# A change to a kernel

A Trainium2 kernel in raw Bass. Each change is traced through the code before it is run; then its result is given, and at the end why.

## The inputs

From the reference program:

~~~python
kernel_name = 'mk_gnn_resnorm_d4_gnn_r16_839b92'
~~~

The reference program's inputs, by name, type and shape:

~~~text
x: float32 [6250, 256]
src: int32 [106250]
dst: int32 [106250]
edge_weight: float32 [106250]
L0_gnn_w_self: float32 [256, 256]
L0_gnn_w_neigh: float32 [256, 256]
L1_gnn_W1: float32 [3, 256, 256]
L1_gnn_b1: float32 [3, 256]
L1_gnn_W2: float32 [3, 256, 256]
L1_gnn_b2: float32 [3, 256]
L1_gnn_eps: float32 [3]
L1_gnn_gamma: float32 [3, 256]
L1_gnn_beta: float32 [3, 256]
L2_gnn_W_gc: float32 [256, 256]
L2_gnn_b_gc: float32 [256]
L2_gnn_W_res: float32 [256, 256]
L2_gnn_b_res: float32 [256]
L2_gnn_Wg: float32 [256, 64]
L2_gnn_bg: float32 [64]
L2_gnn_w1: float32 [64, 256, 512]
L2_gnn_b1: float32 [64, 512]
L2_gnn_w2: float32 [64, 512, 256]
L2_gnn_b2: float32 [64, 256]
L2_gnn_gamma: float32 [256]
L2_gnn_beta: float32 [256]
L3_gnn_weight: float32 [256, 256]
L3_gnn_learnable_diag: float32 [256]
L3_gnn_bias: float32 [256]
~~~

## The kernel

This version passes the check below. Parts that the changes do not touch are left out, as marked.

~~~python
import itertools
import concourse.bass as bass
from concourse import mybir
from contextlib import ExitStack
N = 6250
E = 106250
D = 256
P = 128
NT = -(-N // P)
LAST = N - (NT - 1) * P
NPAD = NT * P
QT = 4
# ... lines 13 to 19 left out
NCH = (-(-((E + (P - 1) * NT) // P) // HALF) | 1) * HALF
# ... lines 21 to 24 left out
PASSES = 6
# ... lines 26 to 37 left out
def general(nc, ctx, a, out, PS):
# ... lines 39 to 44 left out
    def sem(name):
        s = ctx.enter_context(nc.semaphore(f"general_{name}"))
        numbers.append(s.num)
        return s
# ... lines 49 to 55 left out
    X = sb("X", NT * D)
    Hb = sb("Hb", NT * D)
    ACC = sb("ACC", NT * D)
    ring = sb("ring", 4 * QW)
    pick = sb("pick", 2 * QW)
    REC = sb("REC", NCH * 4)
# ... lines 62 to 92 left out
    def bank(b, w=512, off=0):
        return PS[:, b * 512 + off:b * 512 + off + w]
    Z = ring[:, 0:2 * QW]
# ... lines 96 to 167 left out
    s_ys = [sem(f"expert_outputs{j}_stored") for j in range(MB)]
# ... lines 169 to 212 left out
    class Steps:
        def __init__(self, e, s):
            self.e, self.s, self.at, self.n, self.alone = e, s, 0, 0, False
        def link(self, ins):
            ins.then_inc(self.s, 1)
            self.at = self.at + 1
            self.n += 1
            wait(self.e, self.s, self.at) if self.alone else self.e.wait_ge(self.s, self.at)
            self.alone = False
# ... lines 222 to 225 left out
        def sync(self):
            self.e.wait_ge(self.s, self.at)
# ... lines 228 to 235 left out
        last = NT - (NQ - 1) * QT
# ... lines 237 to 254 left out
    def at(buf, c, w=1):
# ... lines 256 to 361 left out
    def expert_scalar(act, S, normalise):
# ... lines 363 to 389 left out
        for q, nt, _ in groups(act):
            normalise("bn", q, nt, part(X, q, nt)).then_inc(s_fin, 1)
    def expert_vector(dve, V, statistics):
# ... lines 393 to 407 left out
        v.tensor_tensor(RT[:, 0:NT], second, best, ALU.subtract).then_inc(s_gap, 1)
# ... lines 409 to 472 left out
        for q, nt, _ in groups(dve):
            acc = tiles(part(ACC, q, nt), nt)
            v.tensor_tensor(acc, acc, vec(3, nt), ALU.subtract).then_inc(s_cen, 1)
# ... lines 476 to 490 left out
    def general_sp(sp):
# ... lines 492 to 527 left out
        sp.dma_start(X[0:LAST, (NT - 1) * D:NT * D], a["x"][(NT - 1) * P:N, :]).then_inc(s_x, 16)
# ... lines 529 to 581 left out
        for j in range(2):
            sp.wait_ge(s_win[j], 16 * ROUND * sum(LOTS) // 2)
# ... lines 584 to 593 left out
    def general_pool(pool):
# ... lines 595 to 623 left out
        def lot_round(k, i):
            r = i * 2 + sum(LOTS[:k])
            for b in range(2):
                if not (fixed(r) and r == 0):
                    wait(pool, s_win[b], (i + sum(LOTS[:k]) // 2) * (16 * ROUND))
                src = pend[:, (r + b) * W:(r + b + 1) * W] if fixed(r) else pend[:, DS((r + b) * W, W)]
                pool.dma_start(LOT[:, b * W:(b + 1) * W], src).then_inc(s_lot[b], 16)
            for b in range(2):
                wait(pool, s_lot[b], (i + sum(LOTS[:k]) // 2) * 16 + 16)
# ... lines 633 to 817 left out
    def general_act(act):
        S = Steps(act, s_act)
# ... lines 820 to 895 left out
        def late(k, q, nt):
            if k in (0, 5):
                normalise(k, q, nt, part(X, q, nt)).then_inc(s_fin, 1)
# ... lines 899 to 931 left out
    def general_dve(dve):
        V = Steps(dve, s_dve)
# ... lines 934 to 936 left out
        v.memset(X[:, (NT - 1) * D:NT * D], 0.0).then_inc(s_clean, 1)
# ... lines 938 to 1002 left out
        A = Steps(dve, s_sorta)
# ... lines 1004 to 1081 left out
        def consume(k, q, nt):
            dve.wait_ge(s_mm, q + NQ * k + 1)
            if k == 4:
# ... lines 1085 to 1087 left out
                v.tensor_copy(at(Hb, q * (QT * NE), nt * NE), bank(6, nt * NE)).then_inc(s_lgc, 1)
# ... lines 1089 to 1174 left out
GT = WT // GC
# ... lines 1176 to 1183 left out
DENSE_PASSES = (1, 2, 3, 4)
# ... lines 1185 to 1188 left out
HELD_IN = {1: DENSE, 2: sorted(DENSE + LATE), 3: sorted(DENSE + LATE), 4: sorted(DENSE + LATE4)}
STORED_AT = {t: i for i, t in enumerate(DENSE + LATE)}
NS = len(STORED_AT)
DBASE = [sum(len(HELD_IN[j]) for j in DENSE_PASSES if j < k) for k in range(PASSES)]
SPARSE = [[t for t in range(NT) if t not in (HELD_IN[k] if k in DENSE_PASSES else WEIGHTED[k])] for k in range(PASSES)]
GROUPS = [GT * len(SPARSE[k]) for k in range(PASSES)]
GBASE = [sum(GROUPS[:k]) for k in range(PASSES + 1)]
DSTEPS = {k: GT * (len(SPARSE[k]) - 2) for k in DENSE_PASSES}
# ... lines 1197 to 1205 left out
BINNED = [(0, t) for t in DENSE] + [(1 if j < SORTED1 else 3, t) for j, t in enumerate(SORT_LATER)]
BIN_AT = [APART * i for i in range(ND)] + [3 + SORT_APART[1] * i for i in range(SORTED1)] + [3 + SORT_APART[3] * i for i in range(NT - ND - SORTED1)]
BUILT = [(0, t) for t in DENSE] + [(1, t) for t in LATE] + [(5, t) for t in WEIGHTED[5]]
# ... lines 1209 to 1223 left out
HEAD_AT = [x for x, n in enumerate(HEAD_PACE) for _ in range(n)]
assert len(HEAD_AT) == HEAD
AW = max(b - a for a, b in zip(QB, QB[1:])) * P // 4
XB = sorted({b for a, e in zip(QB, QB[1:]) for b in (a, (a + e + 1) // 2)} | {NT})
XN = len(XB) - 1
XA = 3
XW = max(b - a for a, b in zip(XB, XB[1:])) * P
RP = 2 * D
HST = RP + 2
PL = NT * HST
HNB = 3
LASTP = 2
PLANE_AT = [0, D]
RBG = -(-NT // 3)
# ... lines 1238 to 1244 left out
OFFSETS = [dict(Z=1, T=2, L=3, A=4, F=5, Q=6, F2=7, N=8, R=9, S=10)] + \
    [dict(O=-1, Z=1, T=2, H=3, L=4, F=5, Q=6, F2=7, R=8, S=9)] * 2 + \
    [dict(O=-1, Z=1, T=2, H=3, L=4, X=4, F=5, Q=6, F2=7, Q2=8, F3=9, N=9, R=10, S=11)] + \
    [dict(O=-1, Z=1, T=2, L=4, F=5, GT=6, G=8, LG=9), dict(Z=1, T=2, L=3, F=4, Q=5, F2=6, N=7)]
STEPS = [GROUPS[k] + max(9, *OFFSETS[k].values()) for k in range(PASSES)]
def dense_step(k, b):
    return (b - HEAD) * DSTEPS[k] // (len(HELD_IN[k]) * NT - HEAD) if b >= HEAD else -1
def widened_at(k, e):
    i, x = divmod(e, XN)
# ... lines 1254 to 1257 left out
def freed_at(k, q):
    i, n = divmod(q, QN)
    return widened_at(k, i * XN + max(x for x in range(XN) if XB[x] < QB[n + 1]))
def _sequence(k):
    due = [(GT * j + GT - 1, 1, q, "sparse", j) for j, q in enumerate(SPARSE[k])]
    if k in DENSE_PASSES:
        due += [(dense_step(k, (i + 1) * NT - 1), 0, q, "dense", i) for i, q in enumerate(HELD_IN[k])]
        ends, step = [], 0
        while due:
            ready = [d for d in due if d[0] <= step]
            if ready and (not ends or step >= ends[-1][0] + 2):
                first = min(ready, key=lambda d: (d[0] + 2 * d[1], d[1]))
                assert step <= first[0] + 2 - (first[1] == 0)
                due.remove(first)
                ends.append((step, *first[2:]))
# ... lines 1273 to 1275 left out
    for i, q in enumerate(WEIGHTED[k]):
        last = BUILD_AT[BUILT.index((k, q))] + LASTB[k]
        ends.append((last + (2 - last) % GT, q, "weighted", i))
    assert len({e for e, *_ in ends}) == NT
    return sorted(ends)
SEQ = [_sequence(k) for k in range(PASSES)]
PLACE = [{tile: p for p, (_, tile, _, _) in enumerate(seq)} for seq in SEQ]
EVENTS = [{} for _ in range(PASSES)]
for _k in range(PASSES):
    for _p, (_e, _t, _, _) in enumerate(SEQ[_k]):
        for _name, _o in OFFSETS[_k].items():
            EVENTS[_k].setdefault(_e + _o, []).append((_name, _p))
IN_ORDER = [next((t for t in range(NT) if PLACE[4][t] > p), NT) for p in range(NT)]
RANKED = [0]
while RANKED[-1] < NT:
    _p = len(RANKED) - 1
    RANKED.append(min(RANKED[-1] + 3, IN_ORDER[min(_p, NT) - 1] if _p else 0))
ROUNDS = len(RANKED) - 1
# ... lines 1294 to 1304 stand in the diff
FIN_5 = FIN_BN + NQ
LN_BN = 5 * NT
LN_5 = LN_BN + NQ
FIRST_ROWS = 30
HCH = 18
NHG = NCH // HCH
assert NHG * HCH == NCH
ONES_AT = {4 + 2 * h: h for h in range(NHG)}
COUNT_AT = {g + 2: h for g, h in ONES_AT.items()}
assert max(COUNT_AT) < GROUPS[2]
WIDEN = {}
REFILL = {}
for _k in DENSE_PASSES:
    for _e in range(len(HELD_IN[_k]) * XN):
        WIDEN.setdefault(widened_at(_k, _e), []).append((_k, _e))
    for _q in range(QA, len(HELD_IN[_k]) * QN):
        REFILL.setdefault(freed_at(_k, _q - QA), []).append((_k, _q))
def gnn(nc, a, out):
# ... lines 1323 to 1327 left out
    with ctx:
# ... lines 1329 to 1337 left out
        def sem(name):
            return fast.enter_context(nc.semaphore(name))
# ... lines 1340 to 1346 left out
        planes = [dram(f"planes{k}", (NPAD, RP)) if k in DENSE_PASSES else None for k in range(PASSES)]
# ... lines 1348 to 1352 left out
        HH = sb("HH", 3 * NT * D)
        ACC, Hb, X = (HH[:, n * NT * D:(n + 1) * NT * D] for n in range(3))
        ring = sb("ring", 4 * QW)
        pick = sb("pick", 2 * QW + 64)
        more = sb("more", RING * GC * (HST + P) - 4 * QW - 2 * QW - 64)
        def rounded(name, at, cols):
            return nc.alloc_sbuf_tensor_at(name, [P, cols], f32r, offset=base + 4 * at)
        WIDE_AT = -(-PL // 8) * 8
        BB = -(-(WIDE_AT + XA * XW) // 8) * 8
        PLANES = rounded("plane_rows", 0, PL)
        WIDE = rounded("wide_blocks", WIDE_AT, XA * XW)
        SLOTR = rounded("slot_rows", 3 * NT * D, RING * GC * HST)
        PICKR = rounded("slot_picks", 3 * NT * D + RING * GC * HST, RING * GC * P)
        REC = sb("REC", NCH * 4)
# ... lines 1367 to 1369 left out
        assert nc.sbuf_base == wv_at + 4 * WBUF * D
        TZ = sb("TZ", D)
# ... lines 1372 to 1374 left out
        HN = sb("HN", HNB * RP)
# ... lines 1376 to 1408 left out
        NEED = TZ[:, P:P + MCR].bitcast(i32)
        assert MC + 2 * MCR + NE <= 2 * D
        nchb, trii, onesl, real = TM1[:, 0:P], TM1[:, P:2 * P], TZ[:, 0:P], tri[:, LAST:LAST + 1]
# ... lines 1412 to 1446 left out
        s_fe = [sem(f"features{j}_stored") for j in range(2)]
        s_xf = sem("features_loaded")
        s_as = [sem(f"dense_tile{j}_stored") for j in range(2)]
        s_al = [sem(f"dense_part{j}_loaded") for j in range(QA)]
        s_ax = sem("dense_parts_widened")
        s_dq = sem("dense_parts_done")
        s_rl = [sem(f"plane_rows{j}_loaded") for j in range(3)]
        s_low = sem("low_parts_made")
        s_hn = [sem(f"new_rows{j}_stored") for j in range(HNB)]
        s_pl = [sem(f"new_planes{j}_stored") for j in range(HNB)]
        s_pp = [pool_sem(f"last_planes{j}_stored") for j in range(HNB)]
        s_hs = [sem(f"own_rows{j}_loaded") for j in range(2)]
        s_acc = [sem(f"second_outputs{j}_loaded") for j in range(len(ACC_PARTS) - 1)]
        s_pick = sem("pick_groups_built")
# ... lines 1461 to 1502 left out
        s_ys = [sem(f"expert_outputs{j}_stored") for j in range(MB)]
# ... lines 1504 to 1515 left out
        def bank(b, w=512, off=0):
            return PS[:, b * 512 + off:b * 512 + off + w]
        R = REC[:, 0:NCH * 3].bitcast(i32).rearrange("p (t f j) -> p t f j", t=NT, f=3)
# ... lines 1519 to 1522 left out
        def plane(n, t, w=D):
            return PLANES[:, t * HST + PLANE_AT[n]:t * HST + PLANE_AT[n] + w]
        PLANES3 = PLANES.rearrange("p (t d) -> p t d", t=NT)
        SLOT3 = SLOTR.rearrange("p (j d) -> p j d", d=HST)
        AB_AT = 3 * NT * D - QA * AW
# ... lines 1528 to 1536 stand in the diff
            v = HH[:, HB + n * EW:HB + (n + 1) * EW]
            return v.bitcast(dt) if dt != f32 else v
        HB = BB + 2 * NT * BC + 8 * WT + 3 * WT + OHW + NT + WT * BC * 5 // 2 + 2 * WT * WT + 8 * BC
        assert WT * (NT + WT) <= WT * BC * 5 // 2 + WT * WT
        SRCI, OHI = ecols(0, i32), ecols(2, i32)
        SHI, SLO = ecols(1), ecols(0)
        assert HB + 3 * EW <= AB_AT
        spot, limit = [0], [PL]
        def scratch(cols, dt=f32):
            v = HH[:, spot[0]:spot[0] + cols]
            spot[0] += cols
            assert spot[0] <= limit[0]
# ... lines 1549 to 1558 left out
        assert spot[0] <= NT * D
# ... lines 1560 to 1562 left out
        X0 = HH[:, spot[0]:spot[0] + NT * D]
        X0_AT = spot[0]
        assert X0_AT + NT * D <= PL
# ... lines 1566 to 1574 left out
        BS = [scratch(WT), scratch(WT), bank(7, WT, 256)] + [scratch(WT) for _ in range(6)]
# ... lines 1576 to 1593 left out
        ENDS = HH[:, S0 + NCH * 4:S0 + NCH * 4 + 8].bitcast(i32)
        ENDH = HH[:, S0 + NCH * 4 + 8:S0 + NCH * 4 + 16]
        GE = HH[:, S0 + NCH * 4 + 16:S0 + NCH * 4 + 16 + ENDB * NT].rearrange("p (b t) -> p b t", b=ENDB)
        PADW = 173
        PADT = [HH[:, S0 + NCH * 4 + 512 + n * PADW:S0 + NCH * 4 + 512 + (n + 1) * PADW].bitcast(i32) for n in range(2)]
        GROW = HH[:, S0 + NCH * 4 + 1024:S0 + NCH * 4 + 1024 + P].bitcast(i32)
        GLT = HH[:, S0 + NCH * 4 + 1024 + P:S0 + NCH * 4 + 1024 + 2 * P]
        RIDX = HH[:, S0 + NCH * 4 + 1536:S0 + NCH * 4 + 1537].bitcast(u32)
        LIM = HH[:, S0 + NCH * 4 + 1537:S0 + NCH * 4 + 1538]
        SLOT = ring[:, 0:SLOTS * RS].rearrange("p (j d) -> p j d", d=RS)
        def slot_row(k, slot, lo, w):
            if k in DENSE_PASSES:
                return SLOTR[:, slot * HST + lo:slot * HST + lo + w]
# ... lines 1607 to 1639 left out
        B5L = HH[:, 0:2 * NT * BC]
# ... lines 1641 to 1654 left out
        assert spot[0] <= NCH
        OWN5 = HH[:, BB + 2 * NT * BC + NCH:BB + 2 * NT * BC + NCH + NT * BC]
# ... lines 1657 to 1664 left out
        class Steps:
            def __init__(self, e, s):
                self.e, self.s, self.at, self.n, self.alone = e, s, 0, 0, False
            def link(self, ins):
                ins.then_inc(self.s, 1)
                self.at = self.at + 1
                self.n += 1
                wait(self.e, self.s, self.at) if self.alone else self.e.wait_ge(self.s, self.at)
                self.alone = False
            def loop(self, start, end, per):
                base, n = self.at, self.n
                with self.e.Fori(start, end) as i:
                    self.at = (i - start) * per + base if per else base
                    yield i
                assert self.n - n == per, (self.n - n, per)
                self.at = base + (end - start) * per
# ... lines 1681 to 1687 left out
        def at(buf, c, w=1):
# ... lines 1689 to 1695 left out
        def part(buf, q, nt):
            return at(buf, q * QW, nt * D)
        def tile(buf, q):
            return buf[:, q * D:(q + 1) * D]
# ... lines 1700 to 1708 left out
        def w_count(k):
            return 16 * sum(W_DMAS[:k + 1])
# ... lines 1711 to 1716 left out
        def sparse_before(k):
            return sum(len(SPARSE[j]) for j in range(k))
# ... lines 1719 to 1722 left out
            return j, GATHERED[j][1]
        def operands_before(k, t):
            return nth(k, PLACE[k][t]) + 1
# ... lines 1726 to 1732 stand in the diff
            return m % NT >= NT - LASTP
        def wait_planes(e, m, at=range(HNB)):
            for j in at:
                late = sum(by_pool(n) for n in range(j, m, HNB))
                early = len(range(j, m, HNB)) - late
                if early:
# ... lines 1739 to 1744 stand in the diff
            return (k - 1) * NT + q
        def fin_count(k, q):
            return (FIN_5 if k == 5 else k * NT) + q
# ... lines 1748 to 1751 left out
        def small(at, k, p):
            return SM[:, at + nth(k, p) % 2:at + nth(k, p) % 2 + 1]
# ... lines 1754 to 1757 left out
        def lanes_at(g):
            free = range(DSTEPS[4], STEPS[4])
            made = 0
            for step in free:
                known = 2 * max([RANKED[p + 1] for p in range(NT) if SEQ[4][p][0] + OFFSETS[4]["LG"] < step] + [0])
# ... lines 1763 to 1767 left out
        def total(k, p, w=D):
            _, q, kind, i = SEQ[k][p]
            if kind == "dense":
                n = DBASE[k] + i
                return bank(5 + n % 2, w), s_dq, XN * (n + 1)
# ... lines 1773 to 1776 left out
        def tile_at(k, p):
            return SEQ[k][p][1]
        def events(k, g):
            return sorted(EVENTS[k].get(g, []), key=lambda e: (e[1], OFFSETS[k][e[0]]))
# ... lines 1781 to 1784 left out
        def build_step(k, g):
            return [(u, g - BUILD_AT[u]) for u, (of, _) in enumerate(BUILT) if of == k and 0 <= g - BUILD_AT[u] <= LASTB[k]]
        def weighted(u):
            return SUMMED.index(BUILT[u]) if BUILT[u] in SUMMED else None
        def pair_at(u, pos):
            own = BUILT[u][1] // 4
            return ([m for m in range(NB - 1) if m != own] + [NB - 1, own])[pos]
# ... lines 1792 to 1809 left out
        def x_tile(k, t):
            return tile(X0 if k == 0 else X, t)
        def hidden_bank(k, b):
            return bank(2, P, D + b * P) if k == 1 else bank(3, P, b * P)
        def layer_bank(k):
            return 4 if k in DENSE_PASSES else 2
        def bins_of(m):
            return [b for b in range(4 * m, 4 * m + 4) if b < NT]
        def weighted_pairs(f):
            return sum(weighted(n // NB) is not None for n in range(max(f, 0)))
        def bin_step(k, g):
            return [(b, SHORT.get(g - BIN_AT[b], -1) if k == 0 else g - BIN_AT[b])
                    for b, (of, _) in enumerate(BINNED) if of == k and 0 <= g - BIN_AT[b] <= 11]
# ... lines 1823 to 1829 stand in the diff
            found = []
            for n in sorted(numbers):
                if found and found[-1][1] == n:
                    found[-1][1] = n + 1
                else:
                    found.append([n, n + 1])
            return [range(lo, hi) for lo, hi in found]
# ... lines 1837 to 1842 left out
        def _(sp):
            sp.wait_ge(s_clean, 1)
            for f, name in enumerate(("dst", "src", "edge_weight")):
# ... lines 1846 to 1855 left out
            def weights(k):
# ... lines 1857 to 1864 left out
                elif k <= 3:
# ... lines 1866 to 1873 left out
                elif k == 4:
# ... lines 1875 to 1887 left out
            for d0 in range(0, NT, 7):
                starts = load_values(sp, STI, d0, 7, FLEN - CAPT)
                for d in range(d0, d0 + 7):
                    if d >= 4:
                        sp.wait_ge(s_r[d % 4], 16 * (d // 4))
                    sp.dma_start(R[:, d], frows[:, DS(starts[d - d0], CAPT)].rearrange("f (p j) -> p f j", p=P)).then_inc(s_r[d % 4], 16)
# ... lines 1894 to 1907 left out
            def store_row(k, p):
                q = tile_at(k, p)
                rows = slice(q * P, (q + 1) * P)
                m = new_row(k, p)
                if k == 4:
                    sp.wait_ge(s_u, nth(4, p) + 1)
                    sp.dma_start(x2_dram[rows, :], new_row_at(m)).then_inc(s_hn[m % HNB], 16)
# ... lines 1915 to 1918 left out
            def store_features(p):
                q = tile_at(3, p)
                sp.wait_ge(s_fin, fin_count(3, p) + 1)
                sp.dma_start(feats_dram[q * P:(q + 1) * P, :], FE[p % 2]).then_inc(s_fe[p % 2], 16)
            def load_first(p):
                q = tile_at(3, p)
                if p >= 3:
                    sp.wait_ge(s_var, ln_count(3, p - 3, 1))
                sp.dma_start(XR[p % 3], planes[1][q * P:(q + 1) * P, 0:D]).then_inc(s_xr[p % 3], 16)
            def store_planes(k, p):
                q = tile_at(k, p)
                m = new_row(k, p)
                if by_pool(m):
                    return
                sp.wait_ge(s_low, m + 1)
                sp.dma_start(planes[k + 1][q * P:(q + 1) * P, :], new_row_at(m, RP)).then_inc(s_pl[m % HNB], 16)
            def load_own(k, p):
                q = tile_at(k, p)
# ... lines 1937 to 1939 left out
            def widened_of(q):
                return sum(b < QB[q + 1] for b in XB[:-1])
            def load_quarter(k, a):
                i, q = divmod(a, QN)
                n = DBASE[k] * QN + a
                if n >= QA:
                    sp.wait_ge(s_ax, XN * ((n - QA) // QN) + widened_of((n - QA) % QN))
# ... lines 1947 to 1952 left out
            def load_rows(k, r):
                n = rebuilt(k, r)
# ... lines 1955 to 1959 left out
                if r == 0 and k > 1:
                    sp.wait_ge(s_dq, XN * DBASE[k])
                if k == 1:
                    over = [q for q in range(NT) if X0_AT + q * D < (3 * r + 3) * HST and X0_AT + (q + 1) * D > 3 * r * HST]
                    if over:
# ... lines 1965 to 1973 stand in the diff
                if k == 4:
                    for j in range(2):
                        sp.wait_ge(s_fe[j], 16 * len(range(j, NT, 2)))
                if k == 2:
                    sp.wait_ge(s_clean, 4)
                    sp.dma_start(SRCI[0:EP, 0:EC], a["src"].rearrange("(p c) -> p c", c=EC)).then_inc(s_in, 16)
                if k == 3:
                    sp.wait_ge(s_hist, NHG)
                for g in range(STEPS[k]):
                    if k < 4 and g == (GROUPS[0] - 8 if k == 0 else DSTEPS[k]):
# ... lines 1984 to 1998 left out
                    for name, p in events(k, g):
                        if name == "O" and k == 4:
                            load_own(k, p)
                        if name == "X":
# ... lines 2003 to 2007 left out
                        if name == "S":
                            store_planes(k, p)
                    if k < 4 and g + 2 in REBUILD[k + 1]:
                        load_rows(k + 1, REBUILD[k + 1][g + 2])
                    if k == 4 and g == 2:
                        sp.wait_ge(s_bin, NT)
                        sp.dma_start(b5_dram, B5ALL).then_inc(s_b5, 16)
                if k < 4:
                    weights(k + 1)
            sp.wait_ge(s_route, 3)
            sp.dma_start(B1R, a["L2_gnn_b1"]).then_inc(s_b1, 16)
            def load_bins(to, t, j):
                sp.dma_start(to.rearrange("p (f c) -> p f c", f=2),
                             b5_dram.rearrange("p (f s c) -> p f s c", f=2, s=NT)[:, :, t, :]).then_inc(s_raw[j], 16)
# ... lines 2022 to 2024 left out
            for e in range(NE):
# ... lines 2026 to 2043 left out
                if e in (10, 20, 30, 40):
                    lo, hi = NT * (e - 10) // 40, NT * e // 40
                    sp.wait_ge(s_route, 4)
                    sp.dma_start(tiles(X[:, lo * D:hi * D], hi - lo),
# ... lines 2048 to 2050 left out
            for j in range(HNB):
                sp.wait_ge(s_hn[j], rows_stored(j, 5 * NT))
            sp.wait_ge(s_cmp, len(SPARSE[5]))
            for j, (lo, hi) in enumerate(zip(ACC_PARTS, ACC_PARTS[1:])):
# ... lines 2055 to 2061 left out
            for q, nt in groups():
                sp.wait_ge(s_fin, q + FIN_BN + 1)
                rows = tables[5][q * QT * P:(q * QT + nt) * P, :]
                sp.dma_start(rows.rearrange("(t p) d -> p t d", p=P), tiles(part(X, q, nt), nt)).then_inc(s_tab, 16)
# ... lines 2066 to 2087 left out
        def _(pool):
# ... lines 2089 to 2104 left out
            def gather(k, g):
# ... lines 2106 to 2111 left out
                for j in range(GC):
                    c = g % GT * GC + j
                    at_rows = IDX5[:, t * WT + c:t * WT + c + 1] if k == 5 else R[:, t, 1, c:c + 1].bitcast(u32)
                    slot = n % RING * GC + j
                    dense = k in DENSE_PASSES
                    to = slot_row(k, slot, 0, RP).bitcast(f32) if dense else slot_row(k, slot, 0, D)
                    pool.indirect_dma_start(to, None, planes[k] if dense else tables[k],
                                            bass.IndirectOffsetOnAxis(ap=at_rows, axis=0)).then_inc(s_slot[slot], 16)
            for k in range(5):
                if k:
                    for p in range(NT - LASTP, NT):
                        m = new_row(k - 1, p)
                        q = tile_at(k - 1, p)
                        pool.wait_ge(s_low, m + 1)
                        pool.dma_start(planes[k][q * P:(q + 1) * P, :], new_row_at(m, RP)).then_inc(s_pp[m % HNB], 16)
# ... lines 2127 to 2129 left out
            for j in range(HNB):
# ... lines 2131 to 2158 left out
        def _(pe):
# ... lines 2160 to 2173 left out
            def products(k, g):
# ... lines 2175 to 2179 left out
                for i in range(GC):
# ... lines 2181 to 2183 left out
                    if k in DENSE_PASSES and k > 1:
                        last = mm(bank(j % 2, RP), slot_pick(k, slot), slot_row(k, slot, 0, RP), start=c == 0, stop=c == WT - 1)
                    elif k == 1:
# ... lines 2187 to 2193 left out
            def dense(k, found):
                for b in found:
                    i, t = divmod(b, NT)
                    n = DBASE[k] + i
                    x = next(x for x in range(XN) if XB[x] <= t < XB[x + 1])
                    e = XN * n + x
                    if t == 0 and n >= 2:
# ... lines 2201 to 2211 stand in the diff
                    if k > 1:
                        last = mm(bank(5 + n % 2, RP), WIDE[:, at_block:at_block + P], plane(0, t, RP), start=t == 0, stop=t == NT - 1)
                    for m in range(2 if k == 1 else 0):
                        w = D + 2 if k == 1 and m == 1 else D
                        last = mm(bank(5 + n % 2, w), WIDE[:, at_block:at_block + P], plane(m, t, w), start=t == 0 and m == 0,
                                  stop=t == NT - 1 and m == 1, skip_group_check=True)
                    if t == XB[x + 1] - 1:
                        last.then_inc(s_dq, 1)
# ... lines 2220 to 2229 left out
            def blocks_of(u, pos, b, sources, targets, slot):
                m, t = pair_at(u, pos), BUILT[u][1]
                spare = (slot - 1) % len(sources)
                for j in range(1 if m == NB - 1 else 2):
                    w = P if m == NB - 1 else 2 * P
                    own = 2 * m + j == t // 2
                    last = mm(bank(b, w, j * 2 * P), sources[slot][:, j * P:(j + 1) * P], targets[slot][:, j * 2 * P:j * 2 * P + w],
                              start=True, stop=not own, skip_group_check=True)
                    for c, half in ((0, 1), (1, 0), (1, 1)) if own else ():
# ... lines 2239 to 2471 left out
            for q, nt in groups():
                if q >= 2:
                    pe.wait_ge(s_var, ln_count("bn", q - 2))
                for h in range(0, nt, 2):
                    w = min(2, nt - h) * D
                    b = 4 + q % 2 * 2 + h // 2
                    mm(bank(b, w), ident[:, :], X[:, q * QW + h * D:q * QW + h * D + w], start=True, stop=False, skip_group_check=True)
# ... lines 2479 to 2492 left out
        def _(act):
            S = Steps(act, s_act)
# ... lines 2495 to 2499 left out
            def norms(p):
# ... lines 2501 to 2504 left out
                S.link(fn(SQ, bank(layer_bank(0), D), ACT.Square, accum_out=small(16, 0, p)))
# ... lines 2506 to 2510 left out
            def operand(p):
# ... lines 2512 to 2516 left out
                fn(TZ[:, :], sums, ACT.Copy).then_inc(s_z, 1)
            def copy_transposes(k, q):
# ... lines 2519 to 2522 left out
                elif n:
# ... lines 2524 to 2532 left out
                last.then_inc(s_m1, 1)
            def normalise(k, p):
                q = tile_at(k, p)
# ... lines 2536 to 2549 stand in the diff
                act.wait_ge(s_gate, p + 1)
                if p:
                    act.wait_ge(s_lg, p)
# ... lines 2553 to 2586 left out
            def source_one_hots(u, pos):
# ... lines 2588 to 2604 left out
                S.link(last)
# ... lines 2606 to 2625 left out
            def widen(k, e):
                i, x = divmod(e, XN)
                q = next(q for q in range(QN) if QB[q] <= XB[x] < QB[q + 1])
                n = DBASE[k] * QN + i * QN + q
                e += DBASE[k] * XN
                if XB[x] == QB[q]:
                    act.wait_ge(s_al[n % QA], 16 * (n // QA + 1))
                if e >= XA:
                    act.wait_ge(s_dq, e - XA + 1)
# ... lines 2635 to 2685 left out
            def first_weights(c):
                wait(act, s_here_w, needs[c])
                fn(W1S[c % 2], HH[:, DS(slots[c] + W_AT, 2 * HID)], ACT.Copy).then_inc(s_w1, 1)
# ... lines 2689 to 2741 left out
        def _(dve):
# ... lines 2743 to 2784 left out
            def sort_into_bins(b, n):
                of, t = BINNED[b]
                dl, own, s1, rank, over, base, most, valid, rest_ = BS
# ... lines 2788 to 2790 left out
                if n == 0:
# ... lines 2792 to 2819 left out
                    v.tensor_reduce(BCNT, OHS1.rearrange("p k s -> p s k"), AX.X, ALU.add).then_inc(s_bd, 1)
# ... lines 2821 to 2844 left out
                if n == 10:
                    dve.wait_ge(s_bp, 2 * b + 2)
                    bins = BINS[b % 2]
                    if b >= 2:
                        dve.wait_ge(s_bin, b - 1)
                        dve.wait_ge(s_oxs, NB * sum(early in BIN_OF for early in range(b - 1)))
# ... lines 2851 to 2902 left out
            def compact(i, n):
# ... lines 2904 to 2906 left out
                if n == 0:
# ... lines 2908 to 2916 left out
                    v.tensor_tensor(PREST, weight, FLD[:, 3, :], ALU.subtract)
# ... lines 2918 to 2921 left out
                    v.tensor_tensor(FLD[:, 5, :], PREST, FLD[:, 4, :], ALU.subtract)
# ... lines 2923 to 2934 left out
                if n == 2:
                    if i == 0:
                        for j in range(HNB):
# ... lines 2938 to 2946 left out
                    V.link(v.tensor_tensor(W5[:, c], W5[:, c], moved(5), ALU.add))
                    v.tensor_scalar(SL5[:, c], moved(2), -1.0, None, ALU.add)
                    V.link(v.tensor_copy(PREST[:, 0:WT], moved(1)))
                    v.scalar_tensor_tensor(IDX5[:, c], PREST[:, 0:WT], float(P), moved(0), ALU.mult, ALU.add).then_inc(s_cmp, 1)
# ... lines 2951 to 2957 stand in the diff
                if g:
                    dve.wait_ge(s_hist, g)
                c = slice(g * HCH, (g + 1) * HCH)
                v.tensor_copy(SLOP, SLO[:, c])
                V.link(v.tensor_copy(SHIP, SHI[:, c]))
                v.tensor_tensor(OHL, LANES1.unsqueeze(1).broadcast_to((P, HCH, P)), SLOP.unsqueeze(2).broadcast_to((P, HCH, P)), ALU.is_equal)
                v.tensor_tensor(OHH, LANES1[:, 0:NT].unsqueeze(1).broadcast_to((P, HCH, NT)),
                                SHIP.unsqueeze(2).broadcast_to((P, HCH, NT)), ALU.is_equal).then_inc(s_oh, 1)
            def background(k, g):
# ... lines 2967 to 2995 left out
                if k == 4:
                    if g == DSTEPS[4]:
                        dve.wait_ge(s_dq, XN * (DBASE[4] + len(HELD_IN[4])))
                    lane_one_hots(lanes_at(g))
                    if g == 2:
# ... lines 3001 to 3006 left out
                        V.link(v.tensor_reduce(HELD5, OWN5.rearrange("p (s c) -> p s c", s=NT), AX.X, ALU.add))
                        v.tensor_reduce(col[:, 11:12], HELD5, AX.X, ALU.add).then_inc(s_bad, 1)
                    if g == 4:
# ... lines 3010 to 3013 left out
                        V.link(v.tensor_reduce(col[0:1, 5:6], HELD5[0:1, :], AX.X, ALU.add))
# ... lines 3015 to 3026 left out
            def operand(k, p):
                n = nth(k, p)
                q = tile_at(k, p)
                sums, s, value = total(k, p)
# ... lines 3031 to 3039 stand in the diff
                    if k > 1:
                        V.link(last)
                        last = v.tensor_tensor(TZ[:, :], TZ[:, :], total(k, p, RP)[0][:, D:RP], ALU.add)
                elif k == 4:
                    V.link(v.tensor_scalar(TZ[:, :], sums, RIN[:, q:q + 1], None, ALU.mult))
                    last = v.scalar_tensor_tensor(TZ[:, :], total(k, p, RP)[0][:, D:RP], RIN[:, q:q + 1], TZ[:, :], ALU.mult, ALU.add)
                else:
                    V.link(v.tensor_tensor(TZ[:, :], sums, row(1), ALU.mult))
                    last = v.tensor_tensor(TZ[:, :], tile(X, q), TZ[:, :], ALU.subtract)
                last.then_inc(s_z, 1)
            def finish(k, p):
                n = nth(k, p)
                q = tile_at(k, p)
                m = new_row(k, p)
# ... lines 3054 to 3056 left out
                if k == 4:
                    if p < HNB:
                        wait_planes(dve, 4 * NT, [m % HNB])
                    else:
                        dve.wait_ge(s_hn[m % HNB], rows_stored(m % HNB, m))
                        dve.wait_ge(s_gate, p - HNB + 1)
                    v.tensor_tensor(new_row_at(m), bank(4, D), row(0), ALU.add).then_inc(s_u, 1)
# ... lines 3064 to 3066 left out
                u = unit(k, p)
                if k == 0:
                    dve.wait_ge(s_nrm, p + 1)
                    V.link(v.tensor_scalar(small(20, 0, p), small(20, 0, p), 1e-12, None, ALU.max))
                    V.link(v.reciprocal(small(20, 0, p), small(20, 0, p)))
                    last = v.scalar_tensor_tensor(u, bank(layer_bank(0), D), small(20, 0, p), tile(X0, q), ALU.mult, ALU.add)
                else:
                    last = v.tensor_tensor(u, bank(layer_bank(k), D), plane(0, q).bitcast(f32) if k in (1, 2, 3) else tile(X, q), ALU.add)
                last.then_inc(s_u, 1)
                dve.wait_ge(s_u, n + 1)
                if k:
                    V.link(v.tensor_tensor(u, u, row(0), ALU.add))
                variance(k, p)
                if k in (1, 2, 3):
                    dve.wait_ge(s_var, ln_count(k, p))
                    V.link(v.scalar_tensor_tensor(u, u, mean_of(k, p), row(1), ALU.subtract, ALU.mult))
            def rescale(k, p):
                q = tile_at(k, p)
                m = new_row(k, p)
                u = unit(k, p)
                if k in (0, 5):
                    scales(k, p)
                    return
                dve.wait_ge(s_sd, ln_count(k, p))
                v.reciprocal(small(8, k, p), small(4, k, p)).then_inc(s_rs, 1)
# ... lines 3092 to 3098 stand in the diff
                    V.link(v.scalar_tensor_tensor(u, u, 0.0, XR[p % 3], ALU.max, ALU.add))
                    variance(3, p)
            def positions(p):
# ... lines 3102 to 3104 left out
                V.link(v.tensor_reduce(RANK[:, c], RMUL[:, 0:n * NE].rearrange("p (n e) -> p n e", e=NE), AX.X, ALU.add))
# ... lines 3106 to 3108 left out
            def ranked(p):
                last = None
                for i, t in enumerate(range(RANKED[p], RANKED[p + 1])):
# ... lines 3112 to 3114 left out
            def best_of(value, chosen, s, q):
                V.link(v.tensor_reduce(value, LT, AX.X, ALU.max))
                V.link(v.scalar_tensor_tensor(TOP, LT, value, IM[:, :], ALU.is_equal, ALU.mult))
                V.link(v.tensor_reduce(chosen, TOP, AX.X, ALU.min))
                return v.tensor_scalar(one_hot_of(s, q), IM[:, :], chosen, None, ALU.is_equal)
            def route(p):
                q = tile_at(4, p)
# ... lines 3122 to 3142 left out
            def lane_one_hots(found):
                for n in found:
# ... lines 3145 to 3147 left out
            def one_pass(k):
                if k == 1:
                    dve.wait_ge(s_prod, group(1, 0))
                    wait_planes(dve, NT)
                    v.memset(PLANES3[:, FIRST_ROWS:NT, RP:HST].bitcast(f32), 1.0).then_inc(s_clean, 1)
                    v.memset(SLOT3[:, :, RP:HST].bitcast(f32), 1.0)
                    for g in range(2):
                        picks(1, g)
                for g in range(STEPS[k]):
# ... lines 3157 to 3159 left out
                    elif ahead < GROUPS[k] + 2 and 0 < k < 4:
# ... lines 3161 to 3169 left out
                    for name, p in events(k, g):
# ... lines 3171 to 3174 left out
                        if name == "F2":
# ... lines 3176 to 3178 left out
                        if name == "R":
# ... lines 3180 to 3183 left out
                    if k == 0 and g == GROUPS[0] - 10:
# ... lines 3185 to 3188 left out
                        v.memset(PLANES3[:, 0:FIRST_ROWS, RP:HST].bitcast(f32), 1.0).then_inc(s_clean, 1)
# ... lines 3190 to 3209 left out
            v.tensor_tensor(RT[:, 0:NT], SECOND, BEST, ALU.subtract).then_inc(s_gap, 1)
# ... lines 3211 to 3282 left out
            for n in range(2 * NT):
# ... lines 3284 to 3294 left out
                if s == 1:
# ... lines 3296 to 3298 left out
                    v.tensor_tensor(CEN[t % 4], tile(ACC, t), row(3), ALU.subtract).then_inc(s_cen, 1)
# ... lines 3300 to 3311 left out
            v.tensor_tensor(row(1), row(1), mean, ALU.subtract).then_inc(s_bns, 1)
# ... lines 3313 to 3372 left out
~~~

## The check

Each version is built for the chip and then run in the instruction-level simulator with its race detector on. The run must end, and the outputs must be finite and agree with the reference within bounds. A version can fail by a data race, a semaphore race, a deadlock, NaN or inf, wrong values, a read of memory that it has not written, or a refusal by the build. The simulator fills memory that was never written with NaN and refuses most reads of bytes that still belong to an earlier tile.

## Change 1, to the kernel above

~~~diff
--- before.py
+++ after.py
@@ -1294,11 +1294,19 @@
 OHN = 24
 PAIRS = 6
 ACC_PARTS = [0, 7, 16, NT]
+IN_PLACE = [{45, 46, 47, 48}] + [{SEQ[_k][p][1] for p in range(NT - 4, NT)} for _k in range(1, 4)] + [set(), set()]
+assert all(SEQ[_k][PLACE[_k][q]][0] + OFFSETS[_k]["F2"] > DSTEPS[_k] for _k in range(1, 4) for q in IN_PLACE[_k])
+RELOADED = [{}]
+for _k in range(1, 5):
+    _rows = [[t for t in range(3 * r, min(3 * r + 3, NT)) if t not in IN_PLACE[_k - 1]] for r in range(RBG)]
+    RELOADED.append({r: found for r, found in enumerate(_rows) if found})
+    assert all(found == list(range(found[0], found[-1] + 1)) for found in RELOADED[_k].values())
+    assert list(RELOADED[_k]) == list(range(len(RELOADED[_k])))
 REBUILD = [{} for _ in range(PASSES + 1)]
 for _k in range(1, 5):
     _at = 0
-    for _r in range(RBG):
-        _stored = max(SEQ[_k - 1][PLACE[_k - 1][t]][0] for t in range(3 * _r, min(3 * _r + 3, NT))) + OFFSETS[_k - 1]["S"]
+    for _r, _found in RELOADED[_k].items():
+        _stored = max(SEQ[_k - 1][PLACE[_k - 1][t]][0] for t in _found) + OFFSETS[_k - 1]["S"]
         _at = max(_at + 1, _stored + 2, (GROUPS[0] - 6 if _k == 1 else DSTEPS[_k - 1] + 1) + _r)
         REBUILD[_k][_at] = _r
 FIN_BN = 4 * NT
@@ -1528,9 +1536,17 @@
         AB = [HH[:, AB_AT + j * AW:AB_AT + (j + 1) * AW].bitcast(u8) for j in range(QA)]
         FE = [HH[:, AB_AT - (j + 1) * D:AB_AT - j * D] for j in range(2)]
         XR = [HH[:, AB_AT - (j + 3) * D:AB_AT - (j + 2) * D] for j in range(3)]
+        def in_place(m):
+            k, p = divmod(m, NT)
+            return SEQ[k][p][1] in IN_PLACE[k]
         def new_row_at(m, w=D):
+            if in_place(m):
+                at = SEQ[m // NT][m % NT][1] * HST
+                return HH[:, at:at + w]
             return HN[:, m % HNB * RP:m % HNB * RP + w]
         def new_low_at(m):
+            if in_place(m):
+                return new_row_at(m, RP)[:, D:RP]
             return HN[:, m % HNB * RP + D:(m % HNB + 1) * RP]
         OHW = HCH * P // 2 + HCH * NT // 2
         def ecols(n, dt=f32):
@@ -1726,7 +1742,7 @@
         def new_row(k, p):
             return k * NT + p
         def rebuilt(k, r):
-            return (k - 1) * RBG + r
+            return sum(len(RELOADED[j]) for j in range(1, k)) + r
         def rows_stored(j, m):
             return 16 * sum(n // NT == 4 for n in range(j, m, HNB))
         def by_pool(m):
@@ -1739,6 +1755,12 @@
                     e.wait_ge(s_pl[j], 16 * early)
                 if late:
                     e.wait_ge(s_pp[j], 16 * late)
+        def wait_new_row(e, m):
+            k = m // NT
+            if not in_place(m):
+                wait_planes(e, m, [m % HNB])
+            elif k:
+                e.wait_ge(s_dq, XN * DBASE[k + 1])
         def nth(k, q):
             return k * NT + q
         def hid(k, q):
@@ -1823,7 +1845,7 @@
         def compaction(c):
             return [(i, c - PACK_AT[i]) for i in range(len(SPARSE[5])) if 0 <= c - PACK_AT[i] <= 5]
         def rows_needed(k, r):
-            return max(new_row(k - 1, PLACE[k - 1][t]) for t in range(3 * r, min(3 * r + 3, NT))) + 1
+            return max(new_row(k - 1, PLACE[k - 1][t]) for t in RELOADED[k][r]) + 1
         w1_rows = a["L2_gnn_w1"].rearrange("e d h -> (e d) h")
         w2_rows = a["L2_gnn_w2"].rearrange("e h d -> (e h) d")
         def clear_ranges():
@@ -1965,9 +1987,10 @@
                         sp.wait_ge(s_u, nth(0, max(PLACE[0][q] for q in over)) + 1)
                 if n >= 3:
                     sp.wait_ge(s_rl[n % 3], 16 * (n // 3))
-                t = min(3, NT - 3 * r)
-                sp.dma_start(PLANES3[:, 3 * r:3 * r + t, 0:RP].bitcast(f32),
-                             planes[k][3 * r * P:(3 * r + t) * P, :].rearrange("(t p) d -> p t d", p=P)).then_inc(s_rl[n % 3], 16)
+                t = len(RELOADED[k][r])
+                at = RELOADED[k][r][0]
+                sp.dma_start(PLANES3[:, at:at + t, 0:RP].bitcast(f32),
+                             planes[k][at * P:(at + t) * P, :].rearrange("(t p) d -> p t d", p=P)).then_inc(s_rl[n % 3], 16)
             for k in range(5):
                 if k in (1, 2, 3):
                     wait_planes(sp, k * NT)
@@ -2201,11 +2224,13 @@
                         pe.wait_ge(s_z, operands_before(*HELD[n - 2]))
                     if t == XB[x]:
                         pe.wait_ge(s_ax, e + 1)
-                    if i == 0 and t % 3 == 0:
+                    if i == 0 and t in IN_PLACE[k - 1]:
+                        pe.wait_ge(s_low, new_row(k - 1, PLACE[k - 1][t]) + 1)
+                    elif i == 0 and t == RELOADED[k][t // 3][0]:
                         r = rebuilt(k, t // 3)
                         if r == 0:
                             pe.wait_ge(s_clean, 2)
-                        if r == FIRST_ROWS // 3:
+                        if k == 1 and r == FIRST_ROWS // 3:
                             pe.wait_ge(s_clean, 3)
                         pe.wait_ge(s_rl[r % 3], 16 * (r // 3 + 1))
                     at_block = e % XA * XW + (t - XB[x]) * P
@@ -2536,14 +2561,14 @@
                 m = new_row(k, p)
                 dst = {0: new_row_at(m), 3: FE[p % 2], 5: tile(Hb, q)}[k]
                 if k == 0:
-                    wait_planes(act, m, [m % HNB])
+                    wait_new_row(act, m)
                 if k == 3 and p >= 2:
                     act.wait_ge(s_fe[p % 2], 16 * (p // 2))
                 act.wait_ge(s_rs, ln_count(k, p, k == 3))
                 last = fn(dst, unit(k, p), ACT.Identity, bias=small(12, k, p), scale=small(8, k, p))
                 if k == 3:
                     S.link(last)
-                    wait_planes(act, m, [m % HNB])
+                    wait_new_row(act, m)
                     last = fn(new_row_at(m), FE[p % 2], ACT.Copy, scale=ROUT[:, q:q + 1])
                 last.then_inc(s_fin, 1)
             def gate_copy(p):
@@ -2951,7 +2976,7 @@
             def low_part(k, p):
                 m = new_row(k, p)
                 dve.wait_ge(s_fin, fin_count(k, p) + 1)
-                wait_planes(dve, m, [m % HNB])
+                wait_new_row(dve, m)
                 V.link(v.tensor_scalar(new_low_at(m).bitcast(i32), new_row_at(m).bitcast(i32), -4096, None, ALU.bitwise_and))
                 v.tensor_tensor(new_low_at(m), new_row_at(m), new_low_at(m), ALU.subtract).then_inc(s_low, 1)
             def one_hot(g):
@@ -3031,9 +3056,12 @@
                 dve.wait_ge(s, value)
                 dve.wait_ge(s_t, n)
                 if k in (1, 2, 3):
-                    r = rebuilt(k, q // 3)
                     hs = plane(0, q).bitcast(f32)
-                    dve.wait_ge(s_rl[r % 3], 16 * (r // 3 + 1))
+                    if q in IN_PLACE[k - 1]:
+                        dve.wait_ge(s_low, new_row(k - 1, PLACE[k - 1][q]) + 1)
+                    else:
+                        r = rebuilt(k, q // 3)
+                        dve.wait_ge(s_rl[r % 3], 16 * (r // 3 + 1))
                     if k == 1:
                         v.tensor_copy(RIN[:, q:q + 1], total(k, p, D + 1)[0][:, D:D + 1])
                     last = v.scalar_tensor_tensor(TZ[:, :], hs, EPS1[:, 0:1], sums, ALU.mult, ALU.add)
@@ -3092,7 +3120,7 @@
                 dve.wait_ge(s_rs, ln_count(k, p))
                 V.link(v.scalar_tensor_tensor(u, u, small(8, k, p), row(2), ALU.mult, ALU.add))
                 if k < 3:
-                    wait_planes(dve, m, [m % HNB])
+                    wait_new_row(dve, m)
                     v.tensor_scalar(new_row_at(m), u, 0.0, None, ALU.max).then_inc(s_fin, 1)
                 else:
                     dve.wait_ge(s_xr[p % 3], 16 * (p // 3 + 1))
~~~

### Trace

1. Hunks in order.
- Constants: `IN_PLACE` (pass 0: tiles 45 to 48; passes 1 to 3: last four places), `RELOADED`, and `REBUILD` over fewer groups.
- `in_place`, `new_row_at`, `new_low_at`: these rows go to `HH` columns `tile*HST`, which alias `PLANES`, instead of `HN`.
- `rebuilt`: numbering of the reloads, hence `s_rl[r % 3]` values.
- `wait_new_row`: in-place rows skip `s_pl`/`s_pp` and, for `k>0`, wait on `s_dq`.
- `rows_needed`: maximum over the reloaded tiles only.
- `load_rows`: partial groups of `PLANES3`.
- PE `dense`: `s_low` for an in-place tile, `s_rl` otherwise.
- ACT `normalise`, DVE `low_part` and `rescale`: `wait_new_row`.
- DVE `operand`: `s_low` or `s_rl`.

2. Addresses. HST = 2*256+2 = 514, PL = 49*514 = 25186. Row 45 is columns 23130 to 23641, row 48 is 24672 to 25183. Each row's writes together cover RP = 512 columns, so the two ones-columns (`RP:HST`) stay with the memsets. The memset of rows 30 to 48 in pass 1 touches other columns than the in-place data. Operands are ordinary fp32 SBUF slices for DVE and ACT; the bytes equal those the DMA wrote through `bitcast(f32)`. Legal.

3. Does an in-place write destroy plane rows that pass k still needs? The dense matmuls of pass k read `plane(0, t, RP)`, in pass 1 `plane(m, t, w)`. `e.wait_ge(s_dq, XN * DBASE[k + 1])` waits for every dense block through pass k. The tile's own residual is read in `finish` (`plane(0, q).bitcast(f32)`) into `u`, linked, before `rescale` writes; in pass 3 ACT follows `s_rs`. Closed. The assertion `F2 > DSTEPS` puts the wait after the last dense step, so DVE does not stop in front of work that it must still feed to PE.

4. Pass 0 has no wait for an in-place row. Could X0 be overwritten? X0_AT is at most 25186-12544 = 12642; its value is on lines left out. If places follow tile order and X0_AT were 12544, row 47 (24158 to 24669) would meet X0 tiles 45 to 47, already read at place 47, and row 48 tiles 47 and 48. For such values it is harmless; for others the deciding lines are missing. No fault is shown.

5. Reload numbering. `RELOADED[1]` has groups 0 to 14, since 45 to 48 leave groups 15 and 16 empty. `rebuilt(1, 14)` = 14, `rebuilt(2, 0)` = 15. The PE, DVE and SP all use `rebuilt`, and SP waits `16 * (n // 3)` before reusing `s_rl[n % 3]`. Consistent. `r == 0` stays pass 1 only, and `k == 1 and r == FIRST_ROWS // 3` keeps r = 10 from any confusion. PE on a tile that is the sole absent group takes the first branch, so no missing key.

6. In-place data reaching PE and DVE. `low_part` increments `s_low` after both halves are there; PE waits `new_row + 1`. DVE low parts run in order of m, so the count names the row. Closed.

7. The stores. `store_planes` still stores every row, from `new_row_at(m, RP)`, with `.then_inc(s_pl[m % HNB], 16)`. Later overwriting of an in-place row in the next pass follows sparse totals that depend on gathers of that table; the pool's waits before its gathers are on lines left out. No data fault shown.

8. What did the replaced `wait_planes(e, m, [m % HNB])` also do? It held row m until store m-3 had landed. As a result `s_pl[j]` had at most one store in flight. Now an in-place row m passes without it. Question: can store m be issued while store m-3 is in flight on the same semaphore? Take m = 46, pass 0, slot 1. SP needs `s_low >= 47`; ACT and DVE for row 46 wait nothing on `s_pl[1]`. Rows 44 and 45 waited for no store later than 42. So no wait on `s_pl[1]` orders store 46 after store 43. SP itself waits on neither in `store_planes`.

9. Is there a wait for the intermediate count? `rows_needed(1, 14)` is over tiles 42 to 44. With places in tile order it is 45, whose wait through `wait_planes` would be `s_pl[0] >= 16*15` (rows 0, 3, ..., 42), `s_pl[1]` and `s_pl[2]` likewise through 43 and 44. The call lies on lines left out in `load_rows`; `rows_needed` serves as its argument.

10. Program order on SP: group 14 has `_at` at least `GROUPS[0] - 6 + 14`, issued two steps earlier, at 49*GT+6. Store 45 comes at end 46*GT-1 plus `S` 10, that is 46*GT+9; store 46 at 47*GT+9. For GT = 2 these are 104, 101 and 103. For every GT of 2 or more both stores precede the wait. Group 13 needs only rows up to 41, thus no earlier reload wait on `s_pl[1]` counts store 43.

11. Meaning: when SP waits for 240 on `s_pl[1]`, stores 43 and 46 have both been issued. The Trainium skill's DMA page says completion is not FIFO per issuing engine, and that two DMAs in flight sharing one semaphore let a wait pass before the earlier has fully landed. If nothing else orders the two, store 46's increments can stand in for store 43's, and the reload would read `planes[1]` row 43 early. In practice store 43 is several steps older, so values would probably be right; the gate on `s_pl[1]` is nevertheless gone. Elsewhere the code keeps this discipline: `sp.wait_ge(s_r[d % 4], 16 * (d // 4))` before the next load, and the `s_rl` wait in step 5.

12. Passes 1 to 3: place 45 follows place 42 on the same semaphore, the same way. The full wait `wait_planes(sp, k * NT)` counts all and is safe; a reload wait counted through 42 after store 45 was issued may not be. Whether one exists depends on `SEQ`. `s_pp` gets at most one store per slot and pass, so it is unaffected.

13. Weighing. Addresses, dense ordering, reload counts and s_low handover hold on the printed lines. The finding is the lost gate between stores m-3 and m on `s_pl`, with an intermediate wait in the reload of group 14. It rests on a hidden wait line and on pass 0 order, so a pass is well possible. The forecast is a semaphore race.

Verdict before the run: it fails with a semaphore race (chance of passing: 46 in 100).

### Result

The version read memory that it had not written, or went out of bounds.

~~~text
RuntimeError: Attempt to read data for sbuf tensor plane_rows_49 (id: 10) accessed memory that's potentially conflicting with
  - HH (line 1345, 
~~~

## Trying a fix

The message, cut after `HH (line 1345,`, refuses a read through `plane_rows_49`, the tensor `PLANES`, of bytes that belong to `HH`. `PLANES` and `HH` alias. The reload wrote through `PLANES3`, but the changed line `return HH[:, at:at + w]` makes `normalise`, `rescale` and `low_part` write in-place rows through `HH`; tile 45 takes columns 45 * 514 = 23130 onward. PE and `operand` then read them through `plane`. The repair must give writer and reader one tensor, with fp32 bytes unchanged. `new_row_at` is the place, because `new_low_at` and the stores call it. Step 8 shows a second loss: SP issues store 46 without waiting for store 43 on `s_pl[1]`. A wait in `store_planes` restores that order without touching the row's early write.

~~~diff
--- before.py
+++ after.py
@@ -1543,5 +1543,5 @@
             if in_place(m):
                 at = SEQ[m // NT][m % NT][1] * HST
-                return HH[:, at:at + w]
+                return PLANES[:, at:at + w].bitcast(f32)
             return HN[:, m % HNB * RP:m % HNB * RP + w]
         def new_low_at(m):
@@ -1954,4 +1954,6 @@
                     return
                 sp.wait_ge(s_low, m + 1)
+                if in_place(m):
+                    wait_planes(sp, m, [m % HNB])
                 sp.dma_start(planes[k + 1][q * P:(q + 1) * P, :], new_row_at(m, RP)).then_inc(s_pl[m % HNB], 16)
             def load_own(k, p):
~~~

Writers, PE, DVE and the stores then name the same tensor, and the fp32 view keeps the bits. The added SP waits count only stores issued earlier, or pool stores of earlier passes, so no cycle appears. Two risks remain. The build may object to compute writes into a rounded tensor through an fp32 view, although memsets already do so. An in-place row of pass 0 may also cover an unread `X0` tile, whose start is left out. A pass is more likely than not. Chance of passing: 72 in 100.

The patched version was refused by the build.

~~~text
DOES NOT COMPILE: [INTERNAL_ERROR] [NCC_INLA001] Unhandled exception with message: === BIR verification failed ===
Reason: Instruction output is consumed by FP32r matmult I-23640 but is not rounded to FP32r
Instruction: I-57739
Opcode: Activation
Instruction Source: (Activation: I-57739)Source Kernel "kernel:"File "kernel.py",line 2570
Output index: 0
Argument AP:
Access Pattern: [[25186,128],[1,256]]
Offset: 23130
Memory Location: {plane_rows_49}@SB<0,4224>(128x100744)#Internal DebugInfo: <plane_rows_49||[128, 25186]>
[cut]
~~~

### A second try, on top of the first

The run shows that the first cause was right and its patch fell short: the verifier now refuses the kernel before the simulator can start. Activation I-57739 at line 2570 writes 256 elements from offset 23130 of `plane_rows_49`, which is `normalise` for tile 45 (45 * 514). FP32r matmult I-23640 reads that memory, so a compute output there must be rounded, and the fp32 view is not. The rest of the message is cut. Rounding would lose the bits that `low_part` and the residual need. The DMA reloads into the same tensor passed the build. A repair therefore makes the row in `HN` and moves it into `PLANES` by an SBUF copy, still without the DRAM reload. Readers, and the next writer of the `HN` slot, must wait for that copy, and the copy must wait for earlier readers of its target.

~~~diff
--- before.py
+++ after.py
@@ -1461,4 +1461,5 @@
         s_rl = [sem(f"plane_rows{j}_loaded") for j in range(3)]
         s_low = sem("low_parts_made")
+        s_ip = sem("rows_put_in_place")
         s_hn = [sem(f"new_rows{j}_stored") for j in range(HNB)]
         s_pl = [sem(f"new_planes{j}_stored") for j in range(HNB)]
@@ -1541,11 +1542,6 @@
             return SEQ[k][p][1] in IN_PLACE[k]
         def new_row_at(m, w=D):
-            if in_place(m):
-                at = SEQ[m // NT][m % NT][1] * HST
-                return PLANES[:, at:at + w].bitcast(f32)
             return HN[:, m % HNB * RP:m % HNB * RP + w]
         def new_low_at(m):
-            if in_place(m):
-                return new_row_at(m, RP)[:, D:RP]
             return HN[:, m % HNB * RP + D:(m % HNB + 1) * RP]
         OHW = HCH * P // 2 + HCH * NT // 2
@@ -1757,9 +1753,9 @@
                     e.wait_ge(s_pp[j], 16 * late)
         def wait_new_row(e, m):
-            k = m // NT
-            if not in_place(m):
-                wait_planes(e, m, [m % HNB])
-            elif k:
-                e.wait_ge(s_dq, XN * DBASE[k + 1])
+            wait_planes(e, m, [m % HNB])
+            if m >= HNB and in_place(m - HNB):
+                e.wait_ge(s_ip, 16 * copied(m - HNB + 1))
+        def copied(m):
+            return sum(in_place(n) for n in range(m))
         def nth(k, q):
             return k * NT + q
@@ -1951,9 +1947,18 @@
                 q = tile_at(k, p)
                 m = new_row(k, p)
+                if in_place(m):
+                    sp.wait_ge(s_low, m + 1)
+                    if k:
+                        sp.wait_ge(s_dq, XN * DBASE[k + 1])
+                    else:
+                        over = [t for t in range(NT) if X0_AT + t * D < q * HST + RP and X0_AT + (t + 1) * D > q * HST]
+                        if over:
+                            sp.wait_ge(s_u, nth(0, max(PLACE[0][t] for t in over)) + 1)
+                    if copied(m):
+                        sp.wait_ge(s_ip, 16 * copied(m))
+                    sp.dma_start(PLANES[:, q * HST:q * HST + RP].bitcast(f32), new_row_at(m, RP)).then_inc(s_ip, 16)
                 if by_pool(m):
                     return
                 sp.wait_ge(s_low, m + 1)
-                if in_place(m):
-                    wait_planes(sp, m, [m % HNB])
                 sp.dma_start(planes[k + 1][q * P:(q + 1) * P, :], new_row_at(m, RP)).then_inc(s_pl[m % HNB], 16)
             def load_own(k, p):
@@ -2228,5 +2233,5 @@
                         pe.wait_ge(s_ax, e + 1)
                     if i == 0 and t in IN_PLACE[k - 1]:
-                        pe.wait_ge(s_low, new_row(k - 1, PLACE[k - 1][t]) + 1)
+                        pe.wait_ge(s_ip, 16 * copied(new_row(k - 1, PLACE[k - 1][t]) + 1))
                     elif i == 0 and t == RELOADED[k][t // 3][0]:
                         r = rebuilt(k, t // 3)
@@ -3061,5 +3066,5 @@
                     hs = plane(0, q).bitcast(f32)
                     if q in IN_PLACE[k - 1]:
-                        dve.wait_ge(s_low, new_row(k - 1, PLACE[k - 1][q]) + 1)
+                        dve.wait_ge(s_ip, 16 * copied(new_row(k - 1, PLACE[k - 1][q]) + 1))
                     else:
                         r = rebuilt(k, q // 3)
@@ -3088,4 +3093,5 @@
                     if p < HNB:
                         wait_planes(dve, 4 * NT, [m % HNB])
+                        dve.wait_ge(s_ip, 16 * copied(m - HNB + 1))
                     else:
                         dve.wait_ge(s_hn[m % HNB], rows_stored(m % HNB, m))
~~~

Only DMAs and memsets write `PLANES` now, as in the passing kernel, so both the ownership and the rounding complaints should go. Every `HN` row again waits for the store three rows before it, which also restores the lost gate on `s_pl`. Copies are issued one at a time, so counts on `s_ip` name their rows. Remaining risks are one more semaphore, left-out users of `HN` or of the target columns in pass 0, and SP stalling on `s_u`. A pass is likelier than not. Chance of passing: 71 in 100.

The patched version passed the check.

The pass bears out the owner and rounding rules together; no hunk was tested alone, and it was not run on a chip. "The run shows that the first cause was right" goes too far: that build was refused before the simulator ran. The patch cures both refusals and keeps the rows off the DRAM reload. It gives up computing them in place and skipping the `HN` slot wait, and adds a copy.

## Why change 1 failed

The deciding rule is the check's own: it refuses most reads of bytes that still belong to another tensor. Equal addresses do not make one tensor: `rounded` calls `alloc_sbuf_tensor_at`, so `PLANES` is separate from `HH`. Before the change the plane columns of every row reached `PLANES` by a DMA under that name, whichever engine had computed them in `HN`.

The second rule is the build's: an engine's output that an FP32r matmul reads must be rounded to FP32r, memsets apart. But for the memsets, it is stated in the second run's message. Writing under the name `HH` had kept these outputs out of that test, and the fp32 view of `PLANES` exposed them. The DMA into the same fp32 view passed the build in the kernel before the change and in the patched version. The copied bits are still unrounded fp32: the patch gets past this rule by making a DMA the writer, not by rounding.

On a chip this read would find the intended bytes, at one address and ordered by `s_low`: the checker alone objects here.

The trace in hindsight. Step 2 went wrong: "Operands are ordinary fp32 SBUF slices for DVE and ACT; the bytes equal those the DMA wrote through `bitcast(f32)`. Legal." It compared addresses and never the tensor under which they are written, nor what a `rounded` tensor asks of an engine that writes it. The printed `PLANES = rounded(...)`, the new `return HH[:, at:at + w]` and the check's sentence about bytes of an earlier tile would have shown the first. Step 6 closed on `s_low`, which settles time and not ownership.

The forecast rested on steps 8 to 12, two stores in flight on one `s_pl`. The lost gate is real in the printed lines, and the DMA page warns of it, but no run shows a failure from it. The patched version does not have it: `wait_new_row` again calls `wait_planes(e, m, [m % HNB])` for every row. Step 10 also took 49 sparse tiles in pass 0, though `SPARSE[0]` leaves out `WEIGHTED[0]`, which is not printed. Step 7 said that `store_planes` stores every row; it returns early under `if by_pool(m)`, so the rows of the last two places are stored by the pool and counted on `s_pp`.

To carry over. When a change moves a write on overlapping SBUF tensors, check that it goes to the tensor, or a view of the tensor, that the later reads name. When an engine's output is then read by an FP32r matmul, check also that it is rounded to FP32r. Equal addresses and a semaphore settle neither.
